# Coarser semaphore steps, drains in place of self-waits, and deeper gather and one-hot rings in a two-phase GNN kernel

A Trainium2 kernel in raw Bass, reviewed for correctness before it was run.

## The reference

~~~python
import numpy as np
import jax
import jax.numpy as jnp
def _softmax(x, axis=-1):
    return jax.nn.softmax(x, axis=axis)
def _gelu(x):
    return jax.nn.gelu(x, approximate=True)
def _silu(x):
    return jax.nn.silu(x)
def _sigmoid(x):
    return jax.nn.sigmoid(x)
def _layernorm(x, axis=-1, eps=1e-05):
    m = jnp.mean(x, axis=axis, keepdims=True)
    v = jnp.var(x, axis=axis, keepdims=True)
    return (x - m) / jnp.sqrt(v + eps)
def _scatter_add(tgt, idx, src, axis=0):
    return tgt.at[idx].add(src)
def _segment_sum(src, seg, n):
    return jax.ops.segment_sum(src, seg, n)
kernel_name = 'mk_gnn_preln_d1_gnn_r8_e1dc40'
def setup_inputs(seed: int=0):
    np.random.seed(seed)
    _w = jnp.asarray
    def _rec_inputs():
        import jax
        import jax.numpy as jnp
        _gk = jax.random.key(seed)
        x = -0.000202 + 1 * jax.random.normal(jax.random.fold_in(_gk, 1), (12500, 128), jnp.float32)
        src = jax.random.randint(jax.random.fold_in(_gk, 2), (200000,), 0, 12500, jnp.int32)
        dst = jax.random.randint(jax.random.fold_in(_gk, 3), (200000,), 0, 12500, jnp.int32)
        _o = jnp.argsort(dst, stable=True)
        src = src[_o]
        dst = dst[_o]
        edge_attr_128 = -8.16379e-05 + 0.999858 * jax.random.normal(jax.random.fold_in(_gk, 12), (200000, 128), jnp.float32)
        edge_weight = jax.random.uniform(jax.random.fold_in(_gk, 13), (200000,), jnp.float32, 0.0, 0.999998)
        return (x, src, dst, edge_attr_128, edge_weight)
    x, src, dst, edge_attr_128, edge_weight = _rec_inputs()
    def _L0_gnn_setup():
        import jax, jax.numpy as jnp
        import numpy as np
        N_NODES = 6250
        N_EDGES = 100000
        D = 128
        EPS = 1e-12
        key = jax.random.key(seed)
        ks = jax.random.split(key, 12)
        s = 1.0 / np.sqrt(D)
        return {'node_features': jax.random.normal(ks[0], (N_NODES, D), jnp.float32), 'edge_features': jax.random.normal(ks[1], (N_EDGES, D), jnp.float32), 'src': jax.random.randint(ks[2], (N_EDGES,), 0, N_NODES, jnp.int32), 'dst': jax.random.randint(ks[3], (N_EDGES,), 0, N_NODES, jnp.int32), 'edge_weight_raw': jax.random.uniform(ks[4], (N_EDGES,), jnp.float32), 'W_pool': jax.random.normal(ks[5], (D, D), jnp.float32) * s, 'b_pool': jnp.zeros((D,), jnp.float32), 'W1_self': jax.random.normal(ks[6], (D, D), jnp.float32) * s, 'W1_neigh': jax.random.normal(ks[7], (D, D), jnp.float32) * s, 'b1': jnp.zeros((D,), jnp.float32), 'W2_self': jax.random.normal(ks[8], (D, D), jnp.float32) * s, 'W2_neigh': jax.random.normal(ks[9], (D, D), jnp.float32) * s, 'b2': jnp.zeros((D,), jnp.float32)}
    _L0_gnn_all = _L0_gnn_setup()
    _L0_gnn_in = {k: v for k, v in _L0_gnn_all.items() if k in ('W_pool', 'b_pool', 'W1_self', 'W1_neigh', 'b1', 'W2_self', 'W2_neigh', 'b2')}
    del _L0_gnn_all
    return {'x': x, 'src': src, 'dst': dst, 'edge_attr_128': edge_attr_128, 'edge_weight': edge_weight, 'L0_gnn_W_pool': _L0_gnn_in['W_pool'], 'L0_gnn_b_pool': _L0_gnn_in['b_pool'], 'L0_gnn_W1_self': _L0_gnn_in['W1_self'], 'L0_gnn_W1_neigh': _L0_gnn_in['W1_neigh'], 'L0_gnn_b1': _L0_gnn_in['b1'], 'L0_gnn_W2_self': _L0_gnn_in['W2_self'], 'L0_gnn_W2_neigh': _L0_gnn_in['W2_neigh'], 'L0_gnn_b2': _L0_gnn_in['b2']}
def reference(x, src, dst, edge_attr_128, edge_weight, L0_gnn_W_pool, L0_gnn_b_pool, L0_gnn_W1_self, L0_gnn_W1_neigh, L0_gnn_b1, L0_gnn_W2_self, L0_gnn_W2_neigh, L0_gnn_b2):
    import jax
    import jax.numpy as jnp
    def _L0_gnn_ref(node_features, edge_features, src, dst, edge_weight_raw, W_pool, b_pool, W1_self, W1_neigh, b1, W2_self, W2_neigh, b2):
        import jax, jax.numpy as jnp
        import numpy as np
        N_NODES = 6250
        N_EDGES = 100000
        D = 128
        EPS = 1e-12
        N = node_features.shape[0]
        deg = jax.ops.segment_sum(jnp.ones_like(edge_weight_raw), dst, num_segments=N)
        wsum = jax.ops.segment_sum(edge_weight_raw, dst, num_segments=N)
        w = edge_weight_raw / jnp.maximum(wsum, EPS)[dst]
        feat = jax.nn.relu(node_features @ W_pool + b_pool)
        msg = feat[src] * w[:, None]
        neigh = jax.ops.segment_max(msg, dst, num_segments=N)
        neigh = jnp.where(deg[:, None] > 0, neigh, 0.0)
        rst = node_features @ W1_self + neigh @ W1_neigh + b1
        nrm = jnp.linalg.norm(rst, axis=1, keepdims=True)
        rst = rst / jnp.maximum(nrm, EPS)
        h = jax.nn.relu(rst)
        msg2 = h[src] * w[:, None]
        neigh2 = jax.ops.segment_sum(msg2, dst, num_segments=N) / jnp.maximum(deg, 1.0)[:, None]
        out = jax.nn.relu(h @ W2_self + neigh2 @ W2_neigh + b2)
        return out
    h = jnp.maximum(_layernorm(x, axis=-1), 0.0)
    x = x + _L0_gnn_ref(h, edge_attr_128, src, dst, edge_weight, L0_gnn_W_pool, L0_gnn_b_pool, L0_gnn_W1_self, L0_gnn_W1_neigh, L0_gnn_b1, L0_gnn_W2_self, L0_gnn_W2_neigh, L0_gnn_b2)
    return x
_drawn_inputs = setup_inputs
def setup_inputs(seed=0):
    import zlib
    import numpy as np
    out = dict(_drawn_inputs(seed))
    spreads = {'L0_gnn_b_pool': (0.0, 0.8), 'L0_gnn_b1': (0.0, 0.8), 'L0_gnn_b2': (0.0, 0.1)}
    factors = {'edge_weight': 8.0, 'L0_gnn_W_pool': 8.0, 'L0_gnn_W1_neigh': 8.0, 'L0_gnn_W2_neigh': 8.0}
    for name, (base, spread) in spreads.items():
        noise = np.random.default_rng([zlib.crc32(name.encode()), seed]).standard_normal(out[name].shape)
        drawn = base * np.exp(spread * noise) if base else spread * noise
        out[name] = jnp.asarray(drawn.astype(out[name].dtype))
    for name, factor in factors.items():
        out[name] = (out[name] * factor).astype(out[name].dtype)
    return out
~~~

## The kernel before

This version passed the check below.

Parts that the change does not touch are left out, as marked.

~~~python
from contextlib import ExitStack
import concourse.bass as bass
from concourse import mybir
P = 128
D = 128
N = 12500
E = 200000
NT = 98
NP = NT * P
TS = 1563
EP = TS * P
T = 16
NB = (TS + T - 1) // T
GT = 4
NGR = (NT + GT - 1) // GT
NG = 16
NX = 16
NS = 3
RW = D + 1
NRS = 3
K = 88
LOADS = [1, 1, 2, 4, 5, 6, 6]
NGX = NGR + K // GT
XAT = {128 + 6 * i: i for i in range(K)}
SEQ = [t for t in range(TS) if t not in XAT]
NJ = NT // 2
SPL = 40
SPL1 = 160
Q1 = [(0, 568 + 64 * i, 64) for i in range(15)]
Q2 = [(1, SPL + 59 * i, 59) for i in range(25)]
QUADS = Q1 + Q2
QN = len(QUADS)
K1 = len(Q1) * NJ
NHOT = 4
def quad_steps(u):
    phase, t, n = QUADS[u]
    t = (t + n + 25) // 4 * 4
    while t % 16 == 8 or phase == 0 and any(t + i in XAT for i in range(4)):
        t += 4
    return range(t, t + 4)
def quad_mul(u):
    return QUADS[u][0] * TS + quad_steps(u)[-1] + 1
PICKS = {(phase, t + j * n // NJ): [] for phase, t, n in QUADS for j in range(NJ)}
for u, (phase, t, n) in enumerate(QUADS):
    for j in range(NJ):
        PICKS[phase, t + j * n // NJ].append((u, j))
SOURCES = {(phase, max(t // T - 3, 0)): u for u, (phase, t, n) in enumerate(QUADS)}
TAKEN = {(phase, t + n + 7): u for u, (phase, t, n) in enumerate(QUADS)}
READ = {(phase, t + n + 11): u for u, (phase, t, n) in enumerate(QUADS)}
SPLIT = [(g, k) for r in range(0, NGR, 2) for k in range(3) for g in range(r, min(r + 2, NGR))]
SPLIT_STEPS = [{n: SPL1 + 4 * n for n in range(len(SPLIT))}, {n: n // 2 for n in range(len(SPLIT))}]
SPLIT_PLACES = [{t: [n for n in places if places[n] == t] for t in places.values()} for places in SPLIT_STEPS]
assert max(SPLIT_PLACES[1]) < SPL
SCALAR_LAG = 6
PAT = {(QUADS[u][0], t): (u, i) for u in range(QN) for i, t in enumerate(quad_steps(u))}
GORD = [(0, t) for t in SEQ if (0, t) not in PAT] + [(1, t) for t in range(TS) if (1, t) not in PAT]
SLOT = {pt: n for n, pt in enumerate(GORD)}
AT = {t: n for n, t in enumerate(SEQ)}
H0 = 3
HE = 92
HS = 34
def slot_of(phase, t):
    return SLOT.get((phase, t))
def column(t):
    return XAT[t] if t in XAT else K + AT[t]
NEG = -1.0e38
TINY = 1e-12
ALU = mybir.AluOpType
ACT = mybir.ActivationFunctionType
# ... lines 70 to 72 left out
TWO = 0x40000000
U8 = mybir.dt.uint8
def tiles_of(g):
    if g >= NGR:
        return range(NGR * GT + (g - NGR) * GT, NGR * GT + (g - NGR + 1) * GT)
    return range(g * GT, min(g * GT + GT, NT))
def steps_of(b):
    return range(b * T, min(b * T + T, TS))
def hist_of(b):
    early = 2 * (HS - H0)
# ... lines 83 to 85 left out
AHEAD = 16
OWN_FIRST, OWN_EACH = 120, 57
OWN = {OWN_FIRST + OWN_EACH * g: g for g in range(NGR + 1)}
assert max(OWN) + AHEAD < TS and OWN_FIRST > len(SPLIT) + AHEAD
def own_groups(b):
    return [g for g in range(3 * b, 3 * b + 3) if 0 <= g < NGR]
# ... lines 92 to 95 left out
def build(nc, x, src, srcq, dstx, ew, w_pool, b_pool, w1s, w1n, b1, w2s, w2n, b2, out):
    feat = nc.dram_tensor("feat_tab", (NP, D), F32).ap()
    htab = nc.dram_tensor("h_tab", (NP, D), F32).ap()
    scan1 = nc.dram_tensor("scan1", (EP, RW), F32).ap()
    scan2 = nc.dram_tensor("scan2", (EP, D), F32).ap()
    own1tab = nc.dram_tensor("own1_tab", (NP, D), F32).ap()
    owntab = nc.dram_tensor("own_tab", (NP, D), F32).ap()
    codes = nc.dram_tensor("codes", (QN, 8 * P), BF16).ap()
    with ExitStack() as ctx:
        def sb(name, shape, dt=F32):
            return ctx.enter_context(nc.sbuf_tensor(name, shape, dt))
        def ps(name, shape, dt=F32):
            return ctx.enter_context(nc.psum_tensor(name, shape, dt))
        def sem(name):
            return ctx.enter_context(nc.semaphore(name))
        A = sb("A", [P, NT, D])
        AB = A[:, :, :].rearrange("p n d -> p (n d)").bitcast(BF16).rearrange("p (n k d) -> p n k d", k=2, d=D)
        G = sb("G", [P, NG, D])
        S = sb("S", [P, NS, T, RW])
        S2 = S[:, :, :, :].rearrange("p n t d -> p n (t d)")[:, :, 0:T * D].rearrange("p n (t d) -> p n t d", d=D)
        SR = (S, S2)
        TMP = S[:, NS - 1, :, :].rearrange("p t d -> p (t d)")[:, 0:TS]
        SRC = sb("SRC", [P, TS], I32)
        nh, nl = T * NT, T * P
        CP = sb("CP", [P, nh + nl])
        CUR = CP[:, 0:TS].bitcast(I32)
        PRV = CP[:, nh:nh + TS].bitcast(I32)
        HI = CP[:, 0:nh].bitcast(BF16).rearrange("p (k n t) -> p k n t", k=4, t=8)
        LO = CP[:, nh:nh + nl].bitcast(BF16).rearrange("p (k n t) -> p k n t", k=4, t=8)
        EW = sb("EW", [P, TS])
        M = sb("M", [P, TS])
        C = sb("C", [P, TS])
        WS = sb("WS", [P, TS])
        HL = sb("HL", [P, TS + 1])
        HB = HL[:, :].bitcast(BF16)[:, 0:TS]
        LB = HL[:, :].bitcast(BF16)[:, TS + 1:2 * TS + 1]
        U = sb("U", [P, K * D])
        XR = U[:, :].rearrange("p (k d) -> p k d", d=D)
        LO1 = U[:, 0:NT * P // 2].bitcast(BF16).rearrange("p (n d) -> p n d", d=D)
        PB = (U[:, NT * P // 2:NT * P // 2 + 28 * P], CP[:, 0:28 * P])
        SE = [v[:, 0:8 * P].rearrange("p (k n) -> p k n", k=2) for v in PB]
        HOT = [v[:, 8 * P:24 * P].bitcast(BF16).rearrange("p (k n) -> p k n", k=NHOT) for v in PB]
        ROWS = [v[:, 24 * P:28 * P] for v in PB]
        at = [0]
        def part(*shape):
            n = 1
            for k in shape:
                n *= k
            at[0] += n
            assert at[0] <= K * D
            v = U[:, at[0] - n:at[0]]
            return v.rearrange("p (a b c) -> p a b c", b=shape[1], c=shape[2])
        NR = part(NRS, GT, RW)
        NTT = part(2, GT, P)
        RST = part(3, GT, D)
        X = part(3, GT, D)
        LU = (K * D - at[0]) // (GT * P // 2) * GT
        LOU = U[:, at[0]:at[0] + LU * P // 2].bitcast(BF16).rearrange("p (n d) -> p n d", d=D)
        LOH = HL[:, 0:(NT - LU) * P // 2].bitcast(BF16).rearrange("p (n d) -> p n d", d=D)
        BB = sb("BB", [P, D])
# ... lines 156 to 158 left out
        QX = first[:, 0:8 * P]
        QB = first[:, 8 * P:12 * P].bitcast(BF16)
        F = sb("F", [P, 3, GT, D])
        FR = sb("FR", [P, RW])
        CX = sb("CX", [P, P + 1])
        W = sb("W", [P, 5, D])
        BO = [sb(f"BO{i}", [P, D]) for i in range(2)]
# ... lines 166 to 181 left out
        iot = scr[:, :].bitcast(I32)
        eps5 = sb("eps5", [P, 1])
        neg = sb("neg", [P, 1])
        st6 = sb("st6", [P, 2, GT, 6])
# ... lines 186 to 225 left out
        s_fst = [sem(f"s_fst{i}") for i in range(3)]
        s_v = sem("s_v")
        s_dg = sem("s_dg")
        s_bc = sem("s_bc")
        s_q = sem("s_q")
        s_g = [sem(f"s_g{i}") for i in range(NG)]
        s_xg = [sem(f"s_xg{i}") for i in range(NX)]
        s_mul = sem("s_mul")
        s_cmb = sem("s_cmb")
        s_wc = sem("s_wc")
        s_ws = sem("s_ws")
# ... lines 237 to 241 left out
        s_hist = sem("s_hist")
        s_hc = sem("s_hc")
        s_cum = sem("s_cum")
        s_e = sem("s_e")
        s_rp = sem("s_rp")
        s_rc = sem("s_rc")
        s_lt = sem("s_lt")
        s_cx = sem("s_cx")
        s_cp = sem("s_cp")
        s_fg = sem("s_fg")
        s_ff = sem("s_ff")
        s_fs = sem("s_fs")
        s_n = [sem(f"s_n{i}") for i in range(NRS * GT)]
        s_sc = sem("s_sc")
        s_mt = sem("s_mt")
        s_nt = sem("s_nt")
        s_mm = sem("s_mm")
        s_rst = sem("s_rst")
        s_ssq = sem("s_ssq")
        s_nsq = sem("s_nsq")
        s_rn = sem("s_rn")
        s_hn = sem("s_hn")
        s_hst = [sem(f"s_hst{i}") for i in range(3)]
        s_qt = sem("s_qt")
        s_qh = sem("s_qh")
        s_qp = sem("s_qp")
        s_qc = sem("s_qc")
        s_x2 = [sem(f"s_xx{i}") for i in range(3)]
        s_y = sem("s_y")
        s_si = [sem(f"s_si{i}") for i in range(2)]
        s_o2 = sem("s_o2")
# ... lines 273 to 309 left out
        def split_done(eng, phase, g, k):
            before = phase * 3 * len(range(g % 2, NGR, 2))
            eng.wait_ge(s_sd[g % 2], before + 3 * (g // 2) + k + 1)
        def scaled(t):
            return (pT, pM)[t // 4 % 2][1][:, t % 4, :]
        def picked(u):
            second = (pR[0], pC)[QUADS[u][0]]
            return (pM[0][:, :, :].rearrange("p a b -> p (a b)"), second[:, :])[u % 2]
        def sources(phase):
# ... lines 319 to 329 left out
        def raw_arrived(eng, g):
# ... lines 331 to 333 left out
            else:
                eng.wait_ge(s_x[max(i for i in range(len(LOADS)) if sum(LOADS[:i]) <= g)], 16)
        block = ctx.enter_context(nc.Block())
        @block.sync
        def _(sp):
# ... lines 339 to 342 left out
            for i, n in enumerate(LOADS):
                a, c = g * GT, min((g + n) * GT, NT)
                sp.dma_start(A[:, a:c, :], x[a * P:c * P, :].rearrange("(j p) d -> p j d", p=P)).then_inc(s_x[i], 16)
                g += n
# ... lines 347 to 349 left out
                if i == 3:
                    sp.dma_start(SRC[:, K:TS], src[:, K:TS]).then_inc(s_src, 16)
                    sp.dma_start(CUR[:, :], dstx[1:EP + 1].rearrange("(p t) -> p t", p=P)).then_inc(s_dst, 16)
                    sp.dma_start(PRV[:, :], dstx[0:EP].rearrange("(p t) -> p t", p=P)).then_inc(s_dst, 16)
                    sp.dma_start(EW[:, :], ew.rearrange("(p t) -> p t", p=P)).then_inc(s_ew, 16)
                    sp.dma_start(QX[0:QN, 4 * P:8 * P].bitcast(I32), srcq).then_inc(s_qi, 16)
            for i, b in enumerate((b1, b2)):
# ... lines 357 to 364 left out
            def store_blocks(phase):
# ... lines 366 to 368 left out
                for b in range(NB):
# ... lines 370 to 377 left out
                    if phase:
                        for g in range(NGR):
                            if b == own_load_block(g):
                                load_nodes(g)
                            if b == own_store_block(g):
                                store_own(g)
                    sp.wait_ge(s_cmb, phase * TS + r[-1] + 1)
                    if phase == 0:
                        sp.wait_ge(s_wc, b + 1)
                    sp.dma_start(tab[:, r[0]:r[-1] + 1, :], SR[phase][:, b % NS, 0:len(r), 0:w])\
                        .then_inc(s_sst[b % NS], 16)
            def load_nodes(g):
                if g >= 3:
                    sp.wait_ge(s_qt, g - 2)
                sp.dma_start(RST[:, g % 3, 0:len(tiles_of(g)), :], rows(htab, g)).then_inc(s_ring[g % 3], 16)
            def store_own(g):
                sp.wait_ge(s_qc, g + 1)
                sp.dma_start(rows(owntab, g), F[:, g % 3, 0:len(tiles_of(g)), :]).then_inc(s_os[g % 3], 16)
            def load_own(g):
                sp.dma_start(RST[:, g % 3, 0:len(tiles_of(g)), :], rows(owntab, g)).then_inc(s_ring[g % 3], 16)
            def load_sources(u):
                phase = QUADS[u][0]
                if phase == 0:
                    sp.wait_ge(s_mul, max(t for t, i in XAT.items() if i * D < NT * P // 2 + 8 * P) + 1)
                else:
                    sp.wait_ge(s_hist, NB)
                if u >= 2:
                    sp.wait_ge(s_o2, (u - 2) * NJ + 1)
                sp.dma_start(SE[phase][:, u % 2, :].bitcast(BF16), codes[u:u + 1, :].to_broadcast([P, 8 * P]))\
                    .then_inc(s_si[u % 2], 16)
            def store_own1(g):
                sp.wait_ge(s_rc, g + 1)
                if g >= 3:
                    arrived(sp, s_os, g - 3)
                sp.dma_start(rows(own1tab, g), raw(g)).then_inc(s_os[g % 3], 16)
            def load_feat(g):
# ... lines 414 to 445 left out
        def _(pool):
            pool.memset(ident[:, :], 0.0).then_inc(s_cst, 1)
            pool.memset(ones[:, :], 1.0).then_inc(s_cst, 1)
            pool.memset(upper[:, :], 1.0).then_inc(s_cst, 1)
            pool.iota(iot[:, :], pattern=[[1, P]], base=0, channel_multiplier=0).then_inc(s_cst, 1)
            pool.iota(ki[:, :], pattern=[[P, NT]], base=0, channel_multiplier=1).then_inc(s_cst, 1)
            pool.iota(qi[:, :], pattern=[[0, 1]], base=-1, channel_multiplier=TS).then_inc(s_cst, 1)
            pool.wait_ge(s_cst, 6)
            pool.affine_select(out=ident[:, :], in_=ident[:, :], compare_op=ALU.not_equal, fill=1.0,
                               base=0, pattern=[[1, P]], channel_multiplier=-1).then_inc(s_cst, 1)
            pool.affine_select(out=upper[:, :], in_=upper[:, :], compare_op=ALU.is_ge, fill=0.0,
                               base=0, pattern=[[1, P]], channel_multiplier=-1).then_inc(s_cst, 1)
            def gather(dst, table, idx, s):
                pool.indirect_dma_start(out=dst, out_offset=None, in_=table,
                                        in_offset=bass.IndirectOffsetOnAxis(ap=idx, axis=0)).then_inc(s, 16)
            def edge_phase(phase):
                table = (feat, htab)[phase]
                for t in [t for ph, t in GORD if ph == phase]:
                    n = slot_of(phase, t)
                    if n >= NG:
                        ph, before = GORD[n - NG]
                        pool.wait_ge(s_mul, ph * TS + before + 1)
                    c = column(t)
                    gather(G[:, n % NG, :], table, SRC[:, c:c + 1], s_g[n % NG])
            def fix_runs(phase):
                tab = (scan1, scan2)[phase]
                w = (RW, D)[phase]
                all_done(pool, s_sst, NB, phase + 1)
                if phase == 0:
                    pool.wait_ge(s_q, 1)
                gather(FR[:, 0:w], tab, q[:, 0:1], s_fg)
                pool.wait_ge(s_ff, phase + 1)
                pool.indirect_dma_start(out=tab, out_offset=bass.IndirectOffsetOnAxis(ap=q[:, 0:1], axis=0),
                                        in_=FR[:, 0:w], in_offset=None).then_inc(s_fs, 16)
                pool.wait_ge(s_fs, 16 * (phase + 1))
            def node_rows(phase):
                tab = (scan1, scan2)[phase]
                w = (RW, D)[phase]
                if phase == 0:
                    pool.wait_ge(s_e, 1)
                for j in range(NT):
                    g = j // GT
                    if j % GT == 0 and g >= NRS:
                        pool.wait_ge(s_mt, phase * NGR + g - NRS + 1)
                        if phase == 0:
                            pool.wait_ge(s_sc, g - NRS + 1)
                    gather(NR[:, g % NRS, j % GT, 0:w], tab, eidx[:, j:j + 1], s_n[j % (NRS * GT)])
            pool.wait_ge(s_srcx, 16)
            for t, i in XAT.items():
                if i >= NX:
                    pool.wait_ge(s_xg[i % NX], 16 * (i // NX))
                gather(XR[:, i, :], x, SRC[:, i:i + 1], s_xg[i % NX])
            pool.wait_ge(s_src, 16)
            all_done(pool, s_fst, NGR)
            edge_phase(0)
            fix_runs(0)
            node_rows(0)
            all_done(pool, s_hst, NGR)
            edge_phase(1)
            fix_runs(1)
            node_rows(1)
        @block.scalar
        def _(act):
            def deviation(g):
                r = tiles_of(g)
                act.wait_ge(s_var, g + 1)
                act.activation(sd[:, r[0]:r[-1] + 1], mv[:, r[0]:r[-1] + 1, 1], ACT.Sqrt,
                               bias=eps5[:, 0:1]).then_inc(s_sq, 1)
            def normalise(g):
                act.wait_ge(s_st, g + 1)
                for j in tiles_of(g):
                    v = raw(g)[:, j % GT, :]
                    ins = act.activation(v, v, ACT.Relu, scale=rstd[:, j:j + 1], bias=nmr[:, j:j + 1])
                ins.then_inc(s_norm, 1)
            def rectify(g):
                act.wait_ge(s_add, g + 1)
                act.activation(projected(g), projected(g), ACT.Relu).then_inc(s_feat, 1)
            act.wait_ge(s_v, 1)
            for i in range(NGR + 3):
                if i < NGR:
# ... lines 526 to 530 left out
                if i == 13:
                    act.wait_ge(s_m, 1)
                    act.activation(C[:, :], M[:, :], ACT.Identity, scale=-NEG, bias=neg[:, 0:1]).then_inc(s_c, 1)
            def multiply(phase, t):
                n = slot_of(phase, t)
                if (phase, t) in PAT:
                    u, i = PAT[phase, t]
                    act.wait_ge(s_pq, u + 1)
                    v = pT[0][:, i, :]
                elif n is None:
                    act.wait_ge(s_feat, NGR + XAT[t] // GT + 1)
                    v = XR[:, XAT[t], :]
                else:
                    arrived(act, s_g, n)
                    v = G[:, n % NG, :]
                if t % 4 == 0 and (phase or t >= 8):
                    act.wait_ge(s_cmb, phase * TS + max(t - 4, 0))
                act.activation(scaled(t), v, ACT.Copy, scale=EW[:, t:t + 1]).then_inc(s_mul, 1)
                if (phase, t) in TAKEN:
                    u = TAKEN[phase, t]
                    act.wait_ge(s_od, (u + 1) * NJ)
                    act.wait_ge(s_pq, u)
                    act.activation(ROWS[phase], picked(u), ACT.Copy).then_inc(s_ac, 1)
            def split(phase, t):
                for n in SPLIT_PLACES[phase].get(t - SCALAR_LAG, ()):
                    g, k = SPLIT[n]
                    if g % 2 == 0:
                        act.wait_ge(s_sp, phase * len(SPLIT) + n + 1)
                        if phase == 0:
                            act.wait_ge(s_mul, t + 1)
                        act.activation(third(phase, g, k), in_quad(pR[0], len(tiles_of(g))),
                                       ACT.Copy).then_inc(s_sd[0], 1)
            act.wait_ge(s_ew, 16)
            act.wait_ge(s_h0, NGR)
            all_done(act, s_fst, NGR)
            for b in range(NB):
                r = steps_of(b)
                for t in r:
                    multiply(0, t)
                    split(0, t)
                if b == 0:
                    act.wait_ge(s_ws, 1)
                if b >= NS:
                    arrived(act, s_sst, b - NS)
                act.activation(S[:, b % NS, 0:len(r), D], WS[:, r[0]:r[-1] + 1], ACT.Copy).then_inc(s_wc, 1)
                if b == 1:
                    act.activation(HB[:, :], PRV, ACT.Copy)
                    act.activation(LB[:, :], CUR, ACT.Copy).then_inc(s_hl, 1)
                if 0 <= b - 1 < NGX - NGR:
                    deviation(NGR + b - 1)
                if 0 <= b - 2 < NGX - NGR:
                    normalise(NGR + b - 2)
                if 0 <= b - 5 < NGX - NGR:
                    rectify(NGR + b - 5)
            for g in range(NGR):
                r = tiles_of(g)
                act.wait_ge(s_rst, g + 1)
                for j in r:
                    ins = act.activation(F[:, g % 3, j % GT, :], RST[:, g % 3, j % GT, :], ACT.Square,
                                         accum_out=ss[:, j:j + 1])
                ins.then_inc(s_ssq, 1)
                act.wait_ge(s_ssq, g + 1)
                act.activation(nr[:, r[0]:r[-1] + 1], ss[:, r[0]:r[-1] + 1], ACT.Sqrt).then_inc(s_nsq, 1)
                act.wait_ge(s_rn, g + 1)
                for j in r:
                    ins = act.activation(A[:, j, :], RST[:, g % 3, j % GT, :], ACT.Relu,
                                         scale=rn[:, j:j + 1])
                ins.then_inc(s_hn, 1)
            act.wait_ge(s_nt, NGR)
            all_done(act, s_hst, NGR)
            for b in range(NB):
                for t in steps_of(b):
                    multiply(1, t)
                    split(1, t)
                    if t in OWN:
                        g = OWN[t]
                        if g < NGR:
                            n = len(tiles_of(g))
                            act.wait_ge(s_qt, g + 1)
                            act.activation(NTT[:, g % 2, 0:n, :], in_quad(pR[0], n), ACT.Copy).then_inc(s_qh, 1)
        @block.vector
        def _(dve):
            chain = [0]
            def link(ins):
                chain[0] += 1
                ins.then_inc(s_v, 1)
                dve.wait_ge(s_v, chain[0])
            dve.memset(neg[:, :], NEG)
            link(dve.memset(eps5[:, :], 1e-5))
            def stats(g):
                raw_arrived(dve, g)
                for j in tiles_of(g):
                    ins = dve.bn_stats(st6[:, g % 2, j % GT, :], raw(g)[:, j % GT, :])
                link(ins)
                for j in tiles_of(g):
                    ins = dve.bn_aggr(mv[:, j, :], st6[:, g % 2, j % GT, :])
                ins.then_inc(s_var, 1)
            def scales(g):
                r = tiles_of(g)
                c = slice(r[0], r[-1] + 1)
                dve.wait_ge(s_sq, g + 1)
                link(dve.reciprocal(rstd[:, c], sd[:, c]))
                dve.scalar_tensor_tensor(out=nmr[:, c], in0=mv[:, c, 0], scalar=-1.0, in1=rstd[:, c],
                                         op0=ALU.mult, op1=ALU.mult).then_inc(s_st, 1)
# ... lines 635 to 649 left out
            for i in range(NGR + 3):
# ... lines 651 to 661 left out
                if i == 14:
                    dve.wait_ge(s_qi, 16)
                    ints = QX[0:QN, :].bitcast(I32)
                    link(dve.tensor_scalar(ints[:, 0:4 * P], ints[:, 4 * P:8 * P], P, None, ALU.add))
                    link(dve.tensor_scalar(ints, ints, 16, TWO, ALU.logical_shift_left, ALU.bitwise_or))
                    dve.tensor_copy(QB[0:QN, :], QX[0:QN, :]).then_inc(s_qe, 1)
            dve.wait_ge(s_ew, 16)
# ... lines 669 to 671 left out
            def prelude():
                dve.tensor_copy(TMP[:, :], CUR[:, :])
                link(dve.tensor_copy(qb[:, :], qi[:, :]))
                dve.tensor_tensor(eqf[:, :], TMP[:, 0:1], TMP[:, TS - 1:TS], ALU.is_equal)
                link(dve.tensor_scalar(WS[:, :], TMP[:, :], TMP[:, 0:1], None, ALU.is_equal, ALU.add,
                                       accum_out=cnt[:, :]))
                link(dve.tensor_tensor(ac[:, :], eqf[:, :], M[:, 0:1], ALU.mult))
                dve.tensor_tensor(q[:, :], qb[:, :], cnt[:, :], ALU.add).then_inc(s_q, 1)
                link(dve.tensor_tensor_scan(TMP[:, :], M[:, :], EW[:, :], 0.0, ALU.mult, ALU.add))
                again = S[:, 1, :, :].rearrange("p t d -> p (t d)")[:, 0:4 * P]
                dve.tensor_copy(again.bitcast(BF16).rearrange("p (n t) -> p n t", t=8),
# ... lines 683 to 690 left out
                dve.wait_ge(s_bc, 1)
                link(dve.tensor_copy(abc[:, :], pC[:, 0:P]))
                link(dve.tensor_scalar(cbc[:, :], abc[:, :], -NEG, NEG, ALU.mult, ALU.add))
                link(dve.tensor_tensor_scan(cwx[:, 1:P + 1], abc[:, :], pC[:, P:2 * P], 0.0, ALU.mult, ALU.add))
                link(dve.tensor_tensor(scr[:, :], cwx[:, 0:P], ident[:, :], ALU.mult))
                link(dve.tensor_reduce(cw1[:, :], scr[:, :], mybir.AxisListType.X, ALU.add))
                dve.tensor_scalar(CUR[:, :], CUR[:, :], 127, None, ALU.bitwise_and)
                link(dve.tensor_copy(pC[:, :], again))
                dve.tensor_tensor_scan(WS[:, :], M[:, :], EW[:, :], cw1[:, 0:1], ALU.mult,
                                       ALU.add).then_inc(s_ws, 1)
            def combine(phase, t):
                b, i = t // T, t % T
                g = scaled(t)
                o = SR[phase][:, b % NS, i, 0:D]
                if i == 0 and b >= NS:
                    arrived(dve, s_sst, b - NS, phase * NB)
                elif i == 0 and phase:
                    dve.wait_ge(s_sst[b], 16 * uses(b, NS, NB))
                if t % 4 == 0:
                    dve.wait_ge(s_mul, phase * TS + min(t + 4, TS))
                if t == 0:
                    dve.tensor_copy(o, g).then_inc(s_cmb, 1)
                    return
                dve.drain()
                prev = SR[phase][:, (t - 1) // T % NS, (t - 1) % T, 0:D]
                if phase == 0:
                    ins = dve.scalar_tensor_tensor(out=o, in0=prev, scalar=C[:, t:t + 1], in1=g,
                                                   op0=ALU.add, op1=ALU.max)
                else:
                    ins = dve.scalar_tensor_tensor(out=o, in0=prev, scalar=M[:, t:t + 1], in1=g,
                                                   op0=ALU.mult, op1=ALU.add)
                ins.then_inc(s_cmb, 1)
            def one_hots(k):
                r = steps_of(k)
                n = len(r)
                if k >= 2:
                    dve.wait_ge(s_hist, k - 1)
                for h in range(0, n, 8):
                    m = min(8, n - h)
                    c = slice(r[0] + h, r[0] + h + m)
                    v = 2 * (k % 2) + h // 8
                    dve.tensor_tensor(HI[:, v, :, 0:m], HB[:, c].unsqueeze(1).to_broadcast([P, NT, m]),
                                      iota2[:, 0:NT, 0:m], ALU.is_equal)
                    ins = dve.tensor_tensor(LO[:, v, :, 0:m], LB[:, c].unsqueeze(1).to_broadcast([P, P, m]),
                                            iota2[:, :, 0:m], ALU.is_equal)
                ins.then_inc(s_oh, 1)
            def run_ends():
                dve.wait_ge(s_hist, NB)
                dve.tensor_copy(deg[:, :], pH[:, 0:NT]).then_inc(s_hc, 1)
                dve.wait_ge(s_hc, 1)
                dve.tensor_scalar(has[:, :], deg[:, :], 1.0, None, ALU.min)
                link(dve.tensor_scalar(ef[:, :], deg[:, :], 1.0, None, ALU.max))
                link(dve.reciprocal(rdeg[:, :], ef[:, :]))
            def run_indices():
                dve.wait_ge(s_cum, 1)
                link(dve.tensor_copy(tot[:, :], pC[:, 0:NT]))
                link(dve.tensor_tensor_scan(inc[:, :], ones[:, 0:NT], tot[:, :], 0.0, ALU.mult, ALU.add))
                link(dve.scalar_tensor_tensor(out=ef[:, :], in0=inc[:, :], scalar=-1.0, in1=tot[:, :],
                                              op0=ALU.add, op1=ALU.subtract))
                link(dve.tensor_tensor(inc[:, :], ef[:, :], pC[:, 256:256 + NT], ALU.add))
                dve.tensor_scalar(eidx[:, :], inc[:, :], 0.0, None, ALU.max).then_inc(s_e, 1)
            def carry(phase):
                w = (abc, cbc)[phase == 0]
                dve.wait_ge(s_lt, phase + 1)
                dve.tensor_tensor_scan(CX[:, 1:P + 1], w[:, :], pC[:, 0:P], 0.0,
                                       (ALU.mult, ALU.add)[phase == 0],
                                       (ALU.add, ALU.max)[phase == 0]).then_inc(s_cx, 1)
                dve.wait_ge(s_cp, phase + 1)
                link(dve.tensor_scalar(scr[:, :], pC[:, P:2 * P], (M, C)[phase == 0][:, 0:1], None,
                                       (ALU.mult, ALU.add)[phase == 0]))
                dve.wait_ge(s_fg, 16 * (phase + 1))
                dve.tensor_tensor(FR[:, 0:D], FR[:, 0:D], scr[:, :],
                                  (ALU.add, ALU.max)[phase == 0]).then_inc(s_ff, 1)
            def pick(u, j):
                phase, k = QUADS[u][0], u * NJ + j
                if j == 0:
                    arrived(dve, s_si, u)
                    dve.wait_ge(s_o2, k)
                    link(dve.tensor_copy(sources(phase), SE[phase][:, u % 2, :]))
                if k >= NHOT:
                    dve.wait_ge(s_od, max(phase * K1, k - NHOT + 1))
                dve.tensor_scalar(HOT[phase][:, k % NHOT, :], sources(phase).bitcast(BF16), kcode[:, j:j + 1], None,
                                  ALU.is_equal).then_inc(s_o2, 1)
            def split(phase, t):
# ... lines 775 to 825 left out
            def node_scales(g):
                r = tiles_of(g)
                c = slice(r[0], r[-1] + 1)
                for j in r:
                    arrived(dve, s_n, j)
                link(dve.tensor_scalar(sc2[:, c], NR[:, g % NRS, 0:len(r), D], TINY, None, ALU.max))
                link(dve.reciprocal(sc1[:, c], sc2[:, c]))
                link(dve.tensor_tensor(sc1[:, c], sc1[:, c], has[:, c], ALU.mult))
                dve.tensor_tensor(sc2[:, c], sc1[:, c], rdeg[:, c], ALU.mult).then_inc(s_sc, 1)
            def copy_rows(phase, g):
# ... lines 836 to 838 left out
            def own_part(phase, j):
                return (X, RST)[phase][:, j // GT % 3, j % GT, :]
            def add_scaled(phase, g, to):
                dve.wait_ge(s_mm, phase * NGR + g + 1)
# ... lines 843 to 848 left out
            for i in range(NGR + 1):
                if i >= 1:
                    g = i - 1
                    if g >= 3:
                        dve.wait_ge(s_hn, g - 2)
                    add_scaled(0, g, RST[:, g % 3, :, :]).then_inc(s_rst, 1)
                if i < NGR:
                    node_scales(i)
                    copy_rows(0, i)
                if i >= 1:
                    r = tiles_of(i - 1)
                    c = slice(r[0], r[-1] + 1)
                    dve.wait_ge(s_nsq, i)
                    link(dve.tensor_scalar(nr[:, c], nr[:, c], TINY, None, ALU.max))
                    dve.reciprocal(rn[:, c], nr[:, c]).then_inc(s_rn, 1)
            dve.wait_ge(s_b, 96)
# ... lines 865 to 872 left out
            for i in range(NGR + 1):
                if i >= 1:
                    g = i - 1
                    n = len(tiles_of(g))
                    link(add_scaled(1, g, pM[g % 2]))
                    arrived(dve, s_x2, g)
                    if g >= 3:
                        arrived(dve, s_ost, g - 3)
                    dve.scalar_tensor_tensor(out=F[:, g % 3, 0:n, :], in0=pM[g % 2][:, 0:n, :], scalar=0.0,
                                             in1=X[:, g % 3, 0:n, :], op0=ALU.max,
                                             op1=ALU.add).then_inc(s_y, 1)
                if i < NGR:
                    copy_rows(1, i)
        @block.tensor
        def _(pe):
# ... lines 888 to 919 left out
            def read_picked(u):
                pe.wait_ge(s_ac, u + 1)
                if u >= 1:
                    pe.wait_ge(s_mul, quad_mul(u - 1))
                for i in range(4):
                    ins = pe.transpose(pT[0][:, i, :], ROWS[QUADS[u][0]][:, i * P:(i + 1) * P], ident[:, :])
                ins.then_inc(s_pq, 1)
            def picks(phase, t):
                for u, j in PICKS.get((phase, t), ()):
# ... lines 929 to 936 left out
                    for i in range(2):
                        hot = HOT[phase][:, k % NHOT, 4 * P * i:4 * P * (i + 1)]
                        v = 2 * j + i
                        pe.matmul(picked(u), AB[:, v, 0, :], hot, start=(v == 0), stop=False)
# ... lines 941 to 966 left out
            for b in range(NB):
# ... lines 968 to 977 left out
                for t in steps_of(b):
# ... lines 979 to 984 left out
                    if t == T * (HE + 2):
                        pe.wait_ge(s_hc, 1)
                        pe.matmul(pC[:, 256:256 + NT], upper[:, :], deg[:, :], start=True, stop=True)
                        pe.matmul(pC[:, 0:NT], ones[:, :], deg[:, :], start=True,
                                  stop=True).then_inc(s_cum, 1)
            def carry(phase):
                pe.wait_ge(s_cmb, (phase + 1) * TS)
                last = TS - 1
                pe.transpose(pC[:, 0:P], SR[phase][:, last // T % NS, last % T, 0:D], ident[:, :]).then_inc(s_lt, 1)
# ... lines 994 to 1011 left out
            def turn_own(g):
# ... lines 1013 to 1016 left out
                for i in range(n):
                    ins = pe.transpose(in_quad(pR[0], n)[:, i, :], RST[:, g % 3, i, :], ident[:, :])
                ins.then_inc(s_qt, 1)
            def project_own(g):
# ... lines 1021 to 1041 left out
_NAMES = ["x", "src", "srcq", "dstx", "ew", "w_pool", "b_pool", "w1s", "w1n", "b1", "w2s", "w2n", "b2"]
def kernel(x, src, dst, edge_attr_128, edge_weight, L0_gnn_W_pool, L0_gnn_b_pool, L0_gnn_W1_self,
# ... lines 1044 to 1046 left out
    from concourse.bass_utils import run_bass_kernel_spmd
    def filled(a, before, n, value):
        a = np.asarray(a)
        o = np.full((n,) + a.shape[1:], value, a.dtype)
# ... lines 1051 to 1062 left out
    for name, a in zip(_NAMES, given):
        a = np.ascontiguousarray(np.asarray(a))
        arrays[f"in_{name}"] = a
        args.append(nc.dram_tensor(f"in_{name}", a.shape, mybir.dt.from_np(a.dtype), kind="ExternalInput").ap())
    out = nc.dram_tensor("out_0", (NP, D), F32, kind="ExternalOutput").ap()
# ... lines 1068 to 1071 left out
~~~

## The change

The change cuts synchronisation cost in the two edge phases. `s_mul` and `s_cmb` now advance once per group of four steps by the group's size, and same-engine waits on `s_v`, `s_ssq`, `s_hc` and `s_mul` become drains. It also deepens the gather ring from 16 to 20 slots and the one-hot ring from 4 to 6. The quad buffers are laid out again, with `ROWS` ahead of `HOT`, and the source load waits until every staged row under the larger area has been consumed.

~~~diff
--- before.py
+++ after.py
@@ -12,9 +12,9 @@
 T = 16
 NB = (TS + T - 1) // T
 GT = 4
 NGR = (NT + GT - 1) // GT
-NG = 16
+NG = 20
 NX = 16
 NS = 3
 RW = D + 1
 NRS = 3
@@ -30,17 +30,21 @@
 Q2 = [(1, SPL + 59 * i, 59) for i in range(25)]
 QUADS = Q1 + Q2
 QN = len(QUADS)
 K1 = len(Q1) * NJ
-NHOT = 4
+NHOT = 6
 def quad_steps(u):
     phase, t, n = QUADS[u]
     t = (t + n + 25) // 4 * 4
     while t % 16 == 8 or phase == 0 and any(t + i in XAT for i in range(4)):
         t += 4
     return range(t, t + 4)
+def through(phase, t):
+    return phase * TS + min(t // 4 * 4 + 4, TS)
+def ends_group(t):
+    return t % 4 == 3 or t == TS - 1
 def quad_mul(u):
-    return QUADS[u][0] * TS + quad_steps(u)[-1] + 1
+    return through(QUADS[u][0], quad_steps(u)[-1])
 PICKS = {(phase, t + j * n // NJ): [] for phase, t, n in QUADS for j in range(NJ)}
 for u, (phase, t, n) in enumerate(QUADS):
     for j in range(NJ):
         PICKS[phase, t + j * n // NJ].append((u, j))
@@ -116,9 +120,9 @@
         SR = (S, S2)
         TMP = S[:, NS - 1, :, :].rearrange("p t d -> p (t d)")[:, 0:TS]
         SRC = sb("SRC", [P, TS], I32)
         nh, nl = T * NT, T * P
-        CP = sb("CP", [P, nh + nl])
+        CP = sb("CP", [P, (12 + 4 * NHOT) * P])
         CUR = CP[:, 0:TS].bitcast(I32)
         PRV = CP[:, nh:nh + TS].bitcast(I32)
         HI = CP[:, 0:nh].bitcast(BF16).rearrange("p (k n t) -> p k n t", k=4, t=8)
         LO = CP[:, nh:nh + nl].bitcast(BF16).rearrange("p (k n t) -> p k n t", k=4, t=8)
@@ -131,12 +135,13 @@
         LB = HL[:, :].bitcast(BF16)[:, TS + 1:2 * TS + 1]
         U = sb("U", [P, K * D])
         XR = U[:, :].rearrange("p (k d) -> p k d", d=D)
         LO1 = U[:, 0:NT * P // 2].bitcast(BF16).rearrange("p (n d) -> p n d", d=D)
-        PB = (U[:, NT * P // 2:NT * P // 2 + 28 * P], CP[:, 0:28 * P])
+        nq = (12 + 4 * NHOT) * P
+        PB = (U[:, NT * P // 2:NT * P // 2 + nq], CP[:, 0:nq])
         SE = [v[:, 0:8 * P].rearrange("p (k n) -> p k n", k=2) for v in PB]
-        HOT = [v[:, 8 * P:24 * P].bitcast(BF16).rearrange("p (k n) -> p k n", k=NHOT) for v in PB]
-        ROWS = [v[:, 24 * P:28 * P] for v in PB]
+        HOT = [v[:, 12 * P:nq].bitcast(BF16).rearrange("p (k n) -> p k n", k=NHOT) for v in PB]
+        ROWS = [v[:, 8 * P:12 * P] for v in PB]
         at = [0]
         def part(*shape):
             n = 1
             for k in shape:
@@ -256,9 +261,8 @@
         s_mt = sem("s_mt")
         s_nt = sem("s_nt")
         s_mm = sem("s_mm")
         s_rst = sem("s_rst")
-        s_ssq = sem("s_ssq")
         s_nsq = sem("s_nsq")
         s_rn = sem("s_rn")
         s_hn = sem("s_hn")
         s_hst = [sem(f"s_hst{i}") for i in range(3)]
@@ -397,9 +401,9 @@
                 sp.dma_start(RST[:, g % 3, 0:len(tiles_of(g)), :], rows(owntab, g)).then_inc(s_ring[g % 3], 16)
             def load_sources(u):
                 phase = QUADS[u][0]
                 if phase == 0:
-                    sp.wait_ge(s_mul, max(t for t, i in XAT.items() if i * D < NT * P // 2 + 8 * P) + 1)
+                    sp.wait_ge(s_mul, through(0, max(t for t, i in XAT.items() if i * D < NT * P // 2 + nq)))
                 else:
                     sp.wait_ge(s_hist, NB)
                 if u >= 2:
                     sp.wait_ge(s_o2, (u - 2) * NJ + 1)
@@ -463,9 +467,9 @@
                 for t in [t for ph, t in GORD if ph == phase]:
                     n = slot_of(phase, t)
                     if n >= NG:
                         ph, before = GORD[n - NG]
-                        pool.wait_ge(s_mul, ph * TS + before + 1)
+                        pool.wait_ge(s_mul, through(ph, before))
                     c = column(t)
                     gather(G[:, n % NG, :], table, SRC[:, c:c + 1], s_g[n % NG])
             def fix_runs(phase):
                 tab = (scan1, scan2)[phase]
@@ -544,9 +548,11 @@
                     arrived(act, s_g, n)
                     v = G[:, n % NG, :]
                 if t % 4 == 0 and (phase or t >= 8):
                     act.wait_ge(s_cmb, phase * TS + max(t - 4, 0))
-                act.activation(scaled(t), v, ACT.Copy, scale=EW[:, t:t + 1]).then_inc(s_mul, 1)
+                ins = act.activation(scaled(t), v, ACT.Copy, scale=EW[:, t:t + 1])
+                if ends_group(t):
+                    ins.then_inc(s_mul, t % 4 + 1)
                 if (phase, t) in TAKEN:
                     u = TAKEN[phase, t]
                     act.wait_ge(s_od, (u + 1) * NJ)
                     act.wait_ge(s_pq, u)
@@ -556,9 +562,9 @@
                     g, k = SPLIT[n]
                     if g % 2 == 0:
                         act.wait_ge(s_sp, phase * len(SPLIT) + n + 1)
                         if phase == 0:
-                            act.wait_ge(s_mul, t + 1)
+                            act.drain()
                         act.activation(third(phase, g, k), in_quad(pR[0], len(tiles_of(g))),
                                        ACT.Copy).then_inc(s_sd[0], 1)
             act.wait_ge(s_ew, 16)
             act.wait_ge(s_h0, NGR)
@@ -585,12 +591,11 @@
             for g in range(NGR):
                 r = tiles_of(g)
                 act.wait_ge(s_rst, g + 1)
                 for j in r:
-                    ins = act.activation(F[:, g % 3, j % GT, :], RST[:, g % 3, j % GT, :], ACT.Square,
+                    act.activation(F[:, g % 3, j % GT, :], RST[:, g % 3, j % GT, :], ACT.Square,
                                          accum_out=ss[:, j:j + 1])
-                ins.then_inc(s_ssq, 1)
-                act.wait_ge(s_ssq, g + 1)
+                act.drain()
                 act.activation(nr[:, r[0]:r[-1] + 1], ss[:, r[0]:r[-1] + 1], ACT.Sqrt).then_inc(s_nsq, 1)
                 act.wait_ge(s_rn, g + 1)
                 for j in r:
                     ins = act.activation(A[:, j, :], RST[:, g % 3, j % GT, :], ACT.Relu,
@@ -609,15 +614,12 @@
                             act.wait_ge(s_qt, g + 1)
                             act.activation(NTT[:, g % 2, 0:n, :], in_quad(pR[0], n), ACT.Copy).then_inc(s_qh, 1)
         @block.vector
         def _(dve):
-            chain = [0]
             def link(ins):
-                chain[0] += 1
-                ins.then_inc(s_v, 1)
-                dve.wait_ge(s_v, chain[0])
+                dve.drain()
             dve.memset(neg[:, :], NEG)
-            link(dve.memset(eps5[:, :], 1e-5))
+            dve.memset(eps5[:, :], 1e-5).then_inc(s_v, 1)
             def stats(g):
                 raw_arrived(dve, g)
                 for j in tiles_of(g):
                     ins = dve.bn_stats(st6[:, g % 2, j % GT, :], raw(g)[:, j % GT, :])
@@ -708,9 +710,9 @@
                     dve.wait_ge(s_sst[b], 16 * uses(b, NS, NB))
                 if t % 4 == 0:
                     dve.wait_ge(s_mul, phase * TS + min(t + 4, TS))
                 if t == 0:
-                    dve.tensor_copy(o, g).then_inc(s_cmb, 1)
+                    dve.tensor_copy(o, g)
                     return
                 dve.drain()
                 prev = SR[phase][:, (t - 1) // T % NS, (t - 1) % T, 0:D]
                 if phase == 0:
@@ -718,9 +720,10 @@
                                                    op0=ALU.add, op1=ALU.max)
                 else:
                     ins = dve.scalar_tensor_tensor(out=o, in0=prev, scalar=M[:, t:t + 1], in1=g,
                                                    op0=ALU.mult, op1=ALU.add)
-                ins.then_inc(s_cmb, 1)
+                if ends_group(t):
+                    ins.then_inc(s_cmb, t % 4 + 1)
             def one_hots(k):
                 r = steps_of(k)
                 n = len(r)
                 if k >= 2:
@@ -736,9 +739,9 @@
                 ins.then_inc(s_oh, 1)
             def run_ends():
                 dve.wait_ge(s_hist, NB)
                 dve.tensor_copy(deg[:, :], pH[:, 0:NT]).then_inc(s_hc, 1)
-                dve.wait_ge(s_hc, 1)
+                dve.drain()
                 dve.tensor_scalar(has[:, :], deg[:, :], 1.0, None, ALU.min)
                 link(dve.tensor_scalar(ef[:, :], deg[:, :], 1.0, None, ALU.max))
                 link(dve.reciprocal(rdeg[:, :], ef[:, :]))
             def run_indices():
~~~

## The check

The check is the build for the chip, then a run in the instruction-level simulator with its race detector on. The run must end, and the outputs must be finite and agree with the reference within bounds. The ways it can end:

A. it passes
B. a data race: two accesses to the same memory (SBUF, PSUM or DRAM) that nothing orders, a PSUM bank conflict among them
C. a semaphore race: a wait that different increments can meet, or an increment or clear that is not ordered with a wait and can change what the wait sees
D. deadlock or hang: instructions wait on each other for ever, whether the build finds the cycle, the simulator stops, or the run times out
E. NaN or inf turns up in an output or on the way
F. wrong values: finite, but they differ from the reference by more than the check allows
G. a read of memory that was never written or still holds another tile's data, or an access out of bounds
H. the build refuses the kernel: no space, an operand or instruction that the hardware rules do not allow, or a check of the builder such as low-precision accumulation
I. the chip stops the program with an error

## The review, before the run

**Group counts.** `ends_group(t)` with `then_inc(s_mul, t % 4 + 1)` adds 4 for 390 groups and 3 at t = 1562, which totals 1563 = TS per phase. `s_cmb` follows the same pattern. The step t = 0 lost its own increment, and the increment at t = 3 covers it.

Scalar waits for `phase * TS + max(t - 4, 0)` and Vector for `phase * TS + min(t + 4, TS)`. Both are group boundaries. Stores wait on `r[-1] + 1`, which is a multiple of 16 or TS.

**Gather ring.** Pool waits for `through(ph, before)` of the entry 20 places back. The rest of that group lies at most three gathers later and is already issued, so there is no cycle.

**Quads.** `quad_steps` are aligned groups of four, so `quad_mul` keeps its old value.

**Drains.** `combine` already relied on `dve.drain()` for a same-engine read after write. `s_v` keeps one increment for Scalar's `wait_ge(s_v, 1)`. Scalar's self-wait on `s_mul` in `split` had to go, because it could sit inside an unfinished group; the drain orders the XR reads before the LO1 writes. The drain after the Square instructions orders `ss` before the Sqrt.

**Layout.** nq = 36·128 = 4608. In U the quad area is columns 6272 to 10880 of 11264, so it fits, and CP is exactly 4608. `HOT` slots 0 to 5 fill 7808 to 10880.

**Build.** CP and G add about 6 KiB per partition. The visible tensors plus plausible hidden ones come close to the roughly 208 KiB that the Trainium skill's SBUF page calls usable, so space is tight. The skill's overview also speaks of compute semaphores stepping by 1, so an increment of 4 is a smaller doubt.

**Least trusted place: the wait in `load_sources`.** The old wait used `8 * P`: i·128 < 7296, so i ≤ 56, t = 464 and the wait was for 465. The new wait uses `nq`: i·128 < 10880, so i ≤ 84 and t = 128 + 504 = 632. `through(0, 632)` is 636.

The quad schedule did not move. `Q1` still starts at 568, and `SOURCES` uses `max(t // T - 3, 0)`, which gives block 32. The SP loop over blocks ends with the store of block b, and `load_sources` is keyed by block, so the call must sit in the omitted lines ahead of that store. SP therefore stops at block 32 until `s_mul` ≥ 636, and the store of block 32 is queued behind that wait.

- Vector at t = 560, the first step of block 35, runs `arrived(dve, s_sst, b - NS, phase * NB)` and needs the store of block 32. `s_cmb` stays at 560.
- Scalar at t = 564 needs `s_cmb` ≥ 560 and passes. At t = 568 it needs 564 and stops. `s_mul` stays at 568.
- SP needs 636. SP, Vector and Scalar wait on one another.

A different call site would not help. `pick(0, 0)` is scheduled from step 568 and waits on `s_si`, which this DMA raises. Vector would stop there while Scalar is still held near 572.

The old wait of 465 was long satisfied by block 32. The old `HOT` ended at column 9344, so its last staged row was read at t = 560, just before `Q1` began. The longer ring needs rows up to t = 632 consumed, and that contradicts a start at 568. Dropping the wait would instead leave a race, since `HOT` slot 5 is written near step 574 over rows read at steps 614 to 632.

**Numerics.** The arithmetic is unchanged.

Chances: A 6%, B 4%, C 2%, D 79%, E 1%, F 1%, G 1%, H 5%, I 1%.

Forecast: D

## The result

The version deadlocked.

~~~text
DeadlockException: Deadlock detected!
simulate(): machine quiescent with 43 timeline(s) still parked — deadlock:
  core 0 I-15608: parked on SemWait { wait: SyncWait { sync_type: semaphore, id: 168, ant_name: Some("s_cmb"), wait_mode: sem_ge_imm, wait_value: Some(564), wait_reg: None }, receive_overhead_ns: 8 }
  core 0 I-15610: parked on DeviceAcquire { device: Engine { engine: Activation, component: WAIT_STAGE }, role: OTHER, parts: DeviceParts { mask: 65535, mode: 0 } }
  core 0 I-15612: parked on DeviceAcquire { device: Engine { engine: Activation, component: WAIT_STAGE }, role: OTHER, parts: DeviceParts { mask: 65535, mode: 0 } }
  core 0 I-15613: parked on DeviceAcquire { device: Engine { engine: Activation, component: WAIT_STAGE }, role: OTHER, parts: DeviceParts { mask: 65535, mode: 0 } }
  core 0 I-24766: parked on SemWait { wait: SyncWait { sync_type: semaphore, id: 176, ant_name: Some("s_sst2"), wait_mode: sem_ge_imm, wait_value: Some(176), wait_reg: None }, receive_overhead_ns: 11 }
  core 0 I-3577: parked on SemWait { wait: SyncWait { sync_type: semaphore, id: 167, ant_name: Some("s_mul"), wait_mode: sem_ge_imm, wait_value: Some(572), wait_reg: None }, receive_overhead_ns: 8 }
  core 0 I-369: parked on SemWait { wait: SyncWait { sync_type: semaphore, id: 167, ant_name: Some("s_mul"), wait_mode: sem_ge_imm, wait_value: Some(636), wait_reg: None }, receive_overhead_ns: 0 }
  core 0 I-37975: parked on DeviceAcquire { device: Engine { engine: PE, component: WAIT_STAGE }, role: OTHER, parts: DeviceParts { mask: 65535, mode: 0 } }
  core 0 I-37975: parked on SemWait { wait: SyncWait { sync_type: semaphore, id: 223, ant_name: Some("s_o2"), wait_mode: sem_ge_imm, wait_value: Some(1), wait_reg: None }, receive_overhead_ns: 29 }
  core 0 I-37976: parked on DeviceAcquire { device: Engine { engine: PE, component: WAIT_STAGE }, role: OTHER, parts: DeviceParts { mask: 65535, mode: 0 } }
  core 0 I-37977: parked on DeviceAcquire { device: Engine { engine: PE, component: WAIT_STAGE }, role: OTHER, parts: DeviceParts { mask: 65535, mode: 0 } }
  core 0 I-37978: parked on DeviceAcquire { device: Engine { engine: PE, component: WAIT_STAGE }, role: OTHER, parts: DeviceParts { mask: 65535, mode: 0 } }
  core 0 I-37979: parked on DeviceAcquire { device: Engine { engine: PE, component: WAIT_STAGE }, role: OTHER, parts: DeviceParts { mask: 65535, mode: 0 } }
  core 0 I-37980: parked on DeviceAcquire { device: Engine { engine: PE, component: WAIT_STAGE }, role: OTHER, parts: DeviceParts { mask: 65535, mode: 0 } }
[cut]
~~~

## The repair

A later version passed the same check. Against the failing version:

~~~diff
--- before.py
+++ after.py
@@ -15,19 +15,19 @@
 NGR = (NT + GT - 1) // GT
 NG = 20
 NX = 16
 NS = 3
 RW = D + 1
 NRS = 3
 K = 88
 LOADS = [1, 1, 2, 4, 5, 6, 6]
 NGX = NGR + K // GT
-XAT = {128 + 6 * i: i for i in range(K)}
+XAT = {128 + 5 * i: i for i in range(K)}
 SEQ = [t for t in range(TS) if t not in XAT]
 NJ = NT // 2
 SPL = 40
 SPL1 = 160
 Q1 = [(0, 568 + 64 * i, 64) for i in range(15)]
 Q2 = [(1, SPL + 59 * i, 59) for i in range(25)]
 QUADS = Q1 + Q2
 QN = len(QUADS)
 K1 = len(Q1) * NJ
@@ -396,19 +396,19 @@
                 sp.dma_start(RST[:, g % 3, 0:len(tiles_of(g)), :], rows(htab, g)).then_inc(s_ring[g % 3], 16)
             def store_own(g):
                 sp.wait_ge(s_qc, g + 1)
                 sp.dma_start(rows(owntab, g), F[:, g % 3, 0:len(tiles_of(g)), :]).then_inc(s_os[g % 3], 16)
             def load_own(g):
                 sp.dma_start(RST[:, g % 3, 0:len(tiles_of(g)), :], rows(owntab, g)).then_inc(s_ring[g % 3], 16)
             def load_sources(u):
                 phase = QUADS[u][0]
                 if phase == 0:
-                    sp.wait_ge(s_mul, through(0, max(t for t, i in XAT.items() if i * D < NT * P // 2 + nq)))
+                    sp.wait_ge(s_mul, through(0, max(t for t, i in XAT.items() if i * D < NT * P // 2 + 8 * P)))
                 else:
                     sp.wait_ge(s_hist, NB)
                 if u >= 2:
                     sp.wait_ge(s_o2, (u - 2) * NJ + 1)
                 sp.dma_start(SE[phase][:, u % 2, :].bitcast(BF16), codes[u:u + 1, :].to_broadcast([P, 8 * P]))\
                     .then_inc(s_si[u % 2], 16)
             def store_own1(g):
                 sp.wait_ge(s_rc, g + 1)
                 if g >= 3:
~~~

## Which parts matter

Each of these was run through the same check:

- only the part of the repair at lines 24 to 24 (from `XAT = {128 + 6 * i: i for i in range(K)}`) of the failing version: passed the check
- only the part of the repair at lines 405 to 405 (from `sp.wait_ge(s_mul, through(0, max(t for t, i in XAT.items() if i * D < `) of the failing version: failed with a data race ("RaceCondition: Single-core race (core 0) / WRITE(U) without proper synchronization with prior op READ(U) which is Activation instruction #930, but this WRITE is only synchronized with Activation instructions through #929. / Prior Instruction I-15617 : ACT Activation wait:S[s_cmb]>=568 out=[dt.float32@pM1_set:[[512, 128], [1, 128]]] in=[dt.float32@U_set+9472:[[11264, 128], [1, 128]], 0, dt.float32@EW_set+572:[[1563, 128], [1, 1]], 0] func=ActivationFunctionType.Copy ")

## Why

**The change that causes it.** The longer one-hot ring makes the phase-0 quad area of `U` longer. `nq = (12 + 4 * NHOT) * P` is 36·128 = 4608, so the area covers columns 6272 to 10880.

`load_sources` now waits for every staged row under that whole area: `through(0, max(t for t, i in XAT.items() if i * D < NT * P // 2 + nq))`. The condition i·128 < 10880 gives i ≤ 84. With `XAT = {128 + 6 * i: i for i in range(K)}` that row is read at t = 632, and `through(0, 632)` is 636.

`SOURCES` still places the load for the quad that starts at 568 at block 568 // 16 − 3 = 32.

**Code order and the cycle.**
- SP comes to the load in its trip for block 32, before that block's store. The call is in lines left out. The report supports the order: s_sst2 ≥ 176 means eleven stores, of blocks 2, 5, …, 32, and the eleventh never arrives.
- Vector needs that store at t = 560, the start of block 35, in `arrived(dve, s_sst, b - NS, phase * NB)`. It has combined up to step 559, so `s_cmb` is 560.
- Scalar at t = 568 waits for `s_cmb` ≥ 564. It has finished group 564–567, so `s_mul` is 568.
- SP waits for `s_mul` ≥ 636, which Scalar raises only after step 635.

SP therefore waits for a later step of Scalar, Scalar for a later step of Vector, and Vector for a later store of SP. The parked waits 636, 564 and 176 are these three. The waits on s_mul ≥ 572 and s_o2 ≥ 1 follow from them. The first is Pool's, by elimination, at a gather whose slot was last used in steps 568–571. The second is PE's, for the first one-hot.

**The repair.** The `XAT` line is necessary and sufficient among the parts run, since alone it passed. With `128 + 5 * i`, row 84 is read at t = 548, so the full-area wait becomes 552. Scalar can bring `s_mul` to 568 before it needs the store of block 32, so the wait is met. The rows under the ring are also read before step 568. This cures the fault, because the reads now come before the area is reused.

The `load_sources` line alone does not cure it. Under the old `XAT` its wait is 468 (i ≤ 56, t = 464), which removes this deadlock but also the order between staged reads and one-hot writes. The race message fits this, though its printed part does not name the writing instruction. The read at U+9472 is row 74, read at step 572. It lies in `HOT` slot 3, columns 9344 to 9856. Slots 0 to 2 lie over rows read at or before step 560.

In the full repair the narrower wait is 412 (row 56, t = 408). It covers the columns the DMA itself writes, `SE`. The later `HOT` writes follow `combine`'s waits on `s_mul`, which has passed 552 by then. That line is not needed for the pass.

**What is not to blame.** Grouped increments, drains, `NG = 20`, the removed `s_ssq` and the new buffer order all stay in the passing version. Rounding to groups does not decide it either: the ungrouped value would be 633, still above 568.

**Not settled.** A later start for `Q1`, or `NHOT` back at 4, is not run. The tool's list is cut.

## On a chip

It would hang on a chip: the three waits block one another in the engines' own program order, so no timing can free them. The Trainium skill's page on debugging hangs names unsatisfiable semaphore waits as a cause of kernel hangs; no run on a chip is shown.

## The review in hindsight

The forecast was right, and for the right cause. The deciding step was to recompute the wait in `load_sources` as 636 and set it against the unmoved schedule: block 32 for the load, t = 560 for Vector's need of that store, and t = 568 for Scalar's stop. The report shows the review's 636 and s_cmb ≥ 564, and s_sst2 ≥ 176 is the store of block 32. The review inferred the place of the call from the block key, and the missing eleventh store bears that out.

Its side remark that dropping the wait would leave a race also fits. The run with only the lowered wait raced on `U`, at row 74 under slot 3, the first slot with rows read after step 568; the review's example was slot 5.

One small flaw lies in the fallback argument, "Vector would stop there while Scalar is still held near 572". With Vector stopped at a pick in step 568, `s_cmb` is 568, so Scalar passes t = 572 and stops at t = 576, where it needs 572. `s_mul` would then be 576, still below 636, so the conclusion holds.

## What to carry to other kernels

When a buffer laid over older data grows, recompute the last step that reads the old data under it, and compare that step with the first step that uses the new buffer. If the last read comes later, a wait wide enough to be safe can deadlock and a narrower one can race, as both runs here show; where every safe wait would deadlock, the schedule or the layout has to change. For a wait placed in an in-order queue, list what stands behind it in that queue and who needs that before the awaited count can be reached.
